# A change to a kernel

A Trainium2 kernel in raw Bass. Each change is traced through the code before it is run; then its result is given, and at the end why.

## The inputs

From the reference program:

~~~python
kernel_name = 'mk_macaron_d2_jaxref_r4_a6fd8c'
~~~

The reference program's inputs, by name, type and shape:

~~~text
L0_attn_hidden_states: float32 [2, 2048, 256]
L0_attn_in_proj_w: float32 [1024, 256]
L0_attn_conv_w: float32 [512, 1, 4]
L0_attn_conv_b: float32 [512]
L0_attn_x_proj_w: float32 [96, 512]
L0_attn_dt_proj_w: float32 [512, 64]
L0_attn_dt_proj_b: float32 [512]
L0_attn_dt_ln_w: float32 [64]
L0_attn_b_ln_w: float32 [16]
L0_attn_c_ln_w: float32 [16]
L0_attn_A_log: float32 [512, 16]
L0_attn_D: float32 [512]
L0_attn_out_proj_w: float32 [256, 512]
L0_ffn_W_exp: float32 [256, 1024]
L0_ffn_b_exp: float32 [1024]
L0_ffn_up_weights: float32 [10, 512, 2, 2]
L0_ffn_up_bias: float32 [1024]
L0_ffn_down_weights: float32 [10, 512, 2, 2]
L0_ffn_W_con: float32 [1024, 256]
L0_ffn_b_con: float32 [256]
L0_ffn_down_bias: float32 [256]
L1_attn_w_qkv: float32 [768, 256]
L1_attn_w_out: float32 [256, 256]
L1_ffn_gate_w: float32 [8, 256]
L1_ffn_fc1_w: float32 [8, 1024, 256]
L1_ffn_fc1_b: float32 [8, 1, 1024]
L1_ffn_fc2_w: float32 [8, 1024, 256]
L1_ffn_fc2_b: float32 [8, 1, 256]
~~~

## The kernel

This version passes the check below. Parts that the changes do not touch are left out, as marked.

~~~python
from contextlib import ExitStack
import concourse.bass as bass
from concourse import mybir
F32 = mybir.dt.float32
BF16 = mybir.dt.bfloat16
F32R = mybir.dt.float32r
I32 = mybir.dt.int32
ALU = mybir.AluOpType
ACT = mybir.ActivationFunctionType
AX = mybir.AxisListType
P = 128
BATCH, SEQ, D = 2, 2048, 256
TOK = BATCH * SEQ
KD = D // P
BLK = 512
NBLK = TOK // BLK
TPB = BLK // P
# ... lines 18 to 20 left out
FH = 1024
FM = FH // P
STAGES = 10
INNER, STATE, TAPS, RANK = 512, 16, 4, 64
IB = INNER // P
XD = RANK + 2 * STATE
HPAD = SEQ + TAPS - 1
HEADS, HD = 16, 16
HPB = P // HD
SPARSE = 64
NSTR = SEQ // SPARSE
QT = SEQ // P
# ... lines 33 to 37 left out
class Room:
    def __init__(self, nc, ctx, tag):
        self.nc, self.ctx, self.tag = nc, ctx, tag
    def sb(self, name, shape, dt=F32):
        return self.ctx.enter_context(self.nc.sbuf_tensor(f"{self.tag}_{name}", shape, dt))
    def ps(self, name, shape, dt=F32):
        return self.ctx.enter_context(self.nc.psum_tensor(f"{self.tag}_{name}", shape, dt))
    def sem(self, name):
        sem = self.nc.alloc_semaphore(f"{self.tag}_{name}")
        Room.sems.append(sem)
        return sem
# ... lines 49 to 59 left out
def low_part(engine, low, x, high):
    return engine.tensor_tensor(low, x, high.bitcast(F32), ALU.subtract)
# ... lines 62 to 105 left out
        xT = [r.sb(f"xT_{part}", [P, KD, n * P], F32R) for part in ("high", "low")]
# ... lines 107 to 111 left out
def fold_block(nc, g, a):
    with ExitStack() as ctx:
# ... lines 114 to 122 left out
        ps = [r.ps(f"ps{i}", [P, BLK]) for i in range(4)]
# ... lines 124 to 126 left out
        w_in = [[r.sem(f"w_{n}_in{b}") for b in range(2)] for n in ("up", "down")]
        dv = r.sem("dv")
        rows = r.sem("rows")
        turned = r.sem("turned")
# ... lines 131 to 174 left out
            nc.vector.tensor_copy(g["w_up"][:], mats[0][0][:]).then_inc(dv, 1)
# ... lines 176 to 201 left out
        def _(pe):
# ... lines 203 to 209 left out
            for m in range(FM):
# ... lines 211 to 215 left out
                if m % 2:
                    t.then_inc(turned, 1)
        @block.scalar
        def _(act):
            for m2 in range(FM // 2):
                act.wait_ge(turned, m2 + 1)
# ... lines 222 to 227 left out
def ffn_block(nc, tag, g, x_in, x_out):
    with ExitStack() as ctx:
# ... lines 230 to 234 left out
        hid_high, hid_low = (r.sb(f"hid_{part}", [P, FM, BLK], F32R) for part in ("high", "low"))
        y = r.sb("y", [P, TPB, D])
        up_w = [r.sb(f"up_{part}", [P, KD, FH], F32R) for part in ("high", "low")]
        down_w = [r.sb(f"down_{part}", [P, FM, D], F32R) for part in ("high", "low")]
        w_high, w_low = r.sem("w_high"), r.sem("w_low")
        h_ps = [r.ps(f"h_ps{i}", [P, BLK]) for i in range(3)]
        y_ps = [r.ps(f"y_ps{i}", [P, BLK])[:, 0:D] for i in range(3)]
        xb_ready, h_ps_ready, hid_ready, low_ready, y_ps_ready, y_ready, stored = (
            r.sem(n) for n in ("xb_ready", "h_ps_ready", "hid_ready", "low_ready", "y_ps_ready", "y_ready", "stored"))
        block = ctx.enter_context(nc.Block())
        LAST = NBLK - 1
        @block.sync
        def _(sp):
            def load(i):
                sp.dma_start(x[:], tiles(x_in, i)).then_inc(s["x_loaded"], 16)
            def store(i):
                sp.wait_ge(y_ready, TPB * (i + 1))
                sp.dma_start(tiles(x_out, i), y[:]).then_inc(stored, 16)
# ... lines 253 to 259 left out
            sp.wait_ge(stored, 16 * NBLK)
        @block.gpsimd
        def _(pool):
            def biased(i):
                pool.wait_ge(s["x_loaded"], 16 * (i + 1))
                pool.wait_ge(y_ready, TPB * i)
                nc.gpsimd.tensor_tensor(xb[:], x[:], g["half_bias"][:].unsqueeze(1).to_broadcast([P, TPB, D]),
                                        ALU.add).then_inc(xb_ready, 1)
# ... lines 268 to 271 left out
        def _(dve):
            def take_y(i):
                dve.wait_ge(xb_ready, i + 1)
                dve.wait_ge(stored, 16 * i)
                for j in range(TPB):
                    dve.wait_ge(y_ps_ready, TPB * i + j + 1)
                    nc.vector.scalar_tensor_tensor(out=y[:, j, :], in0=y_ps[j % 3], scalar=0.5,
                                                   in1=xb[:, j, :], op0=ALU.mult, op1=ALU.add)\
                        .then_inc(y_ready, 1)
            def hid_lows(i):
# ... lines 282 to 292 stand in the diff
                ln_low(nc, dve, i + 1, xT, xT_ps, s)
                take_y(i)
            hid_lows(LAST)
            take_y(LAST)
        @block.scalar
        def _(act):
            def take_xT(i):
                ln_high(nc, act, i, xT, xT_ps, s, h_ps_ready, FM * i)
            def gelu(i):
                act.wait_ge(low_ready, FM * i)
                act.wait_ge(y_ps_ready, TPB * i)
                for m in range(FM):
                    act.wait_ge(h_ps_ready, FM * i + m + 1)
                    for h in (hid_high, hid):
                        nc.scalar.activation(h[:, m, :], h_ps[m % 3][:], ACT.Gelu, bias=g["b_up"][:, m:m + 1],
                                             scale=1.0).then_inc(hid_ready, 1)
            for name, w in (("w_up", up_w), ("w_down", down_w)):
                nc.scalar.copy(w[0][:], g[name][:]).then_inc(w_high, 1)
# ... lines 311 to 316 left out
        def _(pe):
# ... lines 318 to 335 left out
            pe.wait_ge(w_low, 2)
# ... lines 337 to 342 left out
def inproj_block(nc, g, a, x_in, proj_T):
    with ExitStack() as ctx:
# ... lines 345 to 349 left out
        ws = [r.sb(f"w_{part}", [P, KD, 2 * INNER], F32R) for part in ("high", "low")]
        o = [r.sb(f"o{i}", [P, IB, BLK]) for i in range(2)]
        p_ps = [r.ps(f"p_ps{i}", [P, BLK]) for i in range(4)]
        w_in, w_high, w_low, p_ps_ready, o_ready, padded = (
            r.sem(n) for n in ("w_in", "w_high", "w_low", "p_ps_ready", "o_ready", "padded"))
        stored = [r.sem(f"stored{h}") for h in range(2)]
        block = ctx.enter_context(nc.Block())
        LAST = NBLK - 1
# ... lines 358 to 360 left out
        def _(sp):
            out3 = proj_T.rearrange("(k p) t -> p k t", p=P)
            def load(i):
                sp.dma_start(x[:], tiles(x_in, i)).then_inc(s["x_loaded"], 16)
# ... lines 365 to 399 left out
        def _(act):
# ... lines 401 to 413 left out
            nc.scalar.copy(ws[0][:], w[:]).then_inc(w_high, 1)
# ... lines 415 to 420 left out
        def _(pe):
            def project(i):
                pe.wait_ge(s["xT_ready"], KD * (i + 1))
                for m in range(NM):
                    pe.wait_ge(o_ready, NM * i + max(m - 3, 0))
# ... lines 426 to 429 left out
            pe.wait_ge(w_low, 1)
# ... lines 431 to 435 left out
def mamba_block(nc, g, a, x_in, proj_T, bc_T, x_out):
    with ExitStack() as ctx:
# ... lines 438 to 461 left out
        xdT = r.sb("xdT", [XD, BLK])
# ... lines 463 to 476 left out
        s = {n: r.sem(n) for n in names}
        gate_in = [r.sem(f"gate_in{b}") for b in range(2)]
        B_in = [r.sem(f"B_in{b}") for b in range(2)]
        C_in = [r.sem(f"C_in{b}") for b in range(2)]
        block = ctx.enter_context(nc.Block())
        LAST = NBLK - 1
        NORM = 9
        SOFT = 2 * IB + 2
# ... lines 485 to 492 stand in the diff
                eng.wait_ge(s[name], value)
        def all_steps(eng, step, end):
            step(0, 0, True, False)
            with eng.Fori(0, (NBLK - 2) // 2) as i:
                step(i * 2 + 1, 1, False, False)
# ... lines 498 to 502 left out
        def _(sp):
# ... lines 504 to 517 left out
            def store_bc(n):
                sp.wait_ge(s["xdT_ready"], n + 1)
                sp.dma_start(bc_T[:, bass.ds(n * BLK + BLK, BLK)], xdT[RANK:XD, :]).then_inc(s["bc_stored"], 16)
            def store_out(c):
                sp.wait_ge(s["o_ready"], TPB * (c + 1))
                sp.dma_start(tiles(x_out, c), xr[:]).then_inc(s["stored"], 16)
            def step(c):
# ... lines 525 to 536 left out
                if c:
                    store_out(c - 1)
                    sp.wait_ge(s["stored"], 16 * c)
                sp.dma_start(xr[:], tiles(x_in, c)).then_inc(s["x_loaded"], 16)
                if c < LAST:
                    load_quad(c + 1, 1)
            for dst, name in ((conv_w, "conv_w"), (w_x, "x_proj_T"), (w_out, "out_proj_T")):
                sp.dma_start(dst[:], a[name].rearrange("(k p) n -> p k n", p=P)).then_inc(s["w_in"], 16)
            for dst, name in ((conv_b, "conv_b"), (b_dt, "dt_bias"), (skip, "D")):
                sp.dma_start(dst[:], a[name]).then_inc(s["w_in"], 16)
            sp.dma_start(w_dt[:], a["dt_proj_T"]).then_inc(s["w_in"], 16)
            sp.dma_start(ln_w[:], a["xd_ln_w"]).then_inc(s["w_in"], 16)
            sp.dma_start(keep[:], a["keep"]).then_inc(s["w_in"], 16)
# ... lines 550 to 557 left out
            sp.wait_ge(s["stored"], 16 * NBLK)
        @block.gpsimd
        def _(pool):
            def norms(n):
# ... lines 562 to 593 left out
        def _(act):
            def make_u(n, p, half):
                if half == 0:
                    wait(act, "y_ready", FIN * IB * (n - 1))
                for k in (2 * half, 2 * half + 1):
                    act.wait_ge(s["conv_ps_ready"], IB * n + k + 1)
                    nc.scalar.activation(u[p][:, k, :], rot_ps[k % 2][:], ACT.Silu, bias=conv_b[:, k:k + 1],
                                         scale=1.0).then_inc(s["u_ready"], 1)
# ... lines 602 to 606 left out
            def soften(n, p, half):
# ... lines 608 to 616 left out
            def soft_exp(n):
                act.wait_ge(s["softened"], SOFT * n + 2 * IB)
                nc.scalar.activation(soft[:], soft[:], ACT.Exp, scale=-1.0).then_inc(s["softened"], 1)
            def soft_log(n):
                act.wait_ge(s["softened"], SOFT * n + 2 * IB + 1)
                nc.scalar.activation(soft[:], soft[:], ACT.Ln, bias=1.0).then_inc(s["softened"], 1)
            def step(c, q, first, last):
                for gi in range(NG):
# ... lines 625 to 628 left out
                    for m in range(QS):
                        n = quad * QS + m
                        nc.scalar.activation(dA[gi % 2][:, m, :], dt[q][:, k, :], ACT.Exp,
                                             scale=g["neg_A"][:, k, n:n + 1]).then_inc(s["dA_ready"], 1)
# ... lines 633 to 655 left out
        def _(dve):
            def norms(n):
# ... lines 658 to 671 left out
            def scale(n):
# ... lines 673 to 687 left out
            def take_out(c, pair):
# ... lines 689 to 742 left out
        def _(pe):
# ... lines 744 to 762 left out
            def turn(n):
# ... lines 764 to 821 left out
def route_block(nc, tag, g, a, x_in, slots_dram):
    with ExitStack() as ctx:
# ... lines 824 to 859 left out
        def wait(eng, sem, value):
            if not (isinstance(value, int) and value <= 0):
                eng.wait_ge(sem, value)
# ... lines 863 to 992 left out
        def _(pe):
            def turn(i):
# ... lines 995 to 1019 left out
def expert_block(nc, tag, g, a, slots_dram, done_dram):
    with ExitStack() as ctx:
# ... lines 1022 to 1042 left out
        def on(eng, name, value):
# ... lines 1044 to 1063 left out
                sp.dma_start(x[:], tiles(slots_dram, i)).then_inc(s["x_in"], 16)
            def store(i):
                sp.wait_ge(s["y_ready"], TPB * (i + 1))
                sp.dma_start(tiles(done_dram, i), y[:]).then_inc(s["stored"], 16)
# ... lines 1068 to 1086 left out
        def _(pool):
            def split(e, p, n, raw, halves, used, per):
# ... lines 1089 to 1091 left out
                high, low, raw = (t[:].rearrange(flat) for t in (*halves[p], raw))
# ... lines 1093 to 1105 left out
        def _(pe):
            def turn(i):
# ... lines 1108 to 1174 left out
        def _(dve):
# ... lines 1176 to 1179 left out
            def low_hid(i):
                for m in range(EM):
                    dve.wait_ge(s["hid_ready"], 2 * (EM * i + m + 1))
                    low_part(nc.vector, hid_low[:, m, :], hid[:, m, :], hid_high[:, m, :]).then_inc(s["low_ready"], 1)
            def take_y(i, e):
                dve.wait_ge(s["b2_in"], 16 * (e + 1))
                on(dve, "stored", 16 * i)
                for j in range(TPB):
                    dve.wait_ge(s["y_ps_ready"], TPB * i + j + 1)
                    nc.vector.tensor_tensor(y[:, j, :], y_ps[j % 3], b2[:], ALU.add).then_inc(s["y_ready"], 1)
# ... lines 1190 to 1201 left out
def combine_block(nc, tag, g, x_in, done_dram, x_out):
    with ExitStack() as ctx:
# ... lines 1204 to 1207 left out
        x_loaded = [r.sem(f"x_loaded{b}") for b in range(2)]
        stored = [r.sem(f"stored{b}") for b in range(2)]
        fetched = [r.sem(f"fetched{b}") for b in range(NB)]
        added = r.sem("added")
        block = ctx.enter_context(nc.Block())
        @block.sync
        def _(sp):
            def load(i):
                if i >= 2:
                    sp.wait_ge(stored[i % 2], 16 * (i // 2))
                sp.dma_start(x[i % 2][:], tiles(x_in, i)).then_inc(x_loaded[i % 2], 16)
            load(0)
            load(1)
            for i in range(NBLK):
                sp.wait_ge(added, 2 * TPB * (i + 1))
                sp.dma_start(tiles(x_out, i), x[i % 2][:]).then_inc(stored[i % 2], 16)
                if i + 2 < NBLK:
                    load(i + 2)
            for b in range(2):
                sp.wait_ge(stored[b], 16 * (NBLK // 2))
# ... lines 1228 to 1239 left out
        def _(dve):
            for i in range(NT):
# ... lines 1242 to 1244 left out
                for j in range(TOPK):
                    c = j * NT + i
                    if j:
                        dve.wait_ge(added, 2 * i + 1)
                    nc.vector.scalar_tensor_tensor(out=x[b][:, t, :], in0=got[j][i % NB][:],
                                                   scalar=g["share"][:, c:c + 1], in1=x[b][:, t, :],
                                                   op0=ALU.mult, op1=ALU.add).then_inc(added, 1)
# ... lines 1252 to 1258 stand in the diff
        s["minus_half"] = g["minus_half"]
        w = {n: r.sb(n, [P, KD, D]) for n in ("wq_T", "wk_T", "wv_T")}
# ... lines 1261 to 1269 stand in the diff
        LAST = NBLK - 1
# ... lines 1271 to 1276 stand in the diff
            for name, t in w.items():
                sp.dma_start(t[:], a[name].rearrange("(k p) n -> p k n", p=P)).then_inc(w_in, 16)
            for b in range(BATCH):
                for c in range(2 * D // P):
                    sp.dma_start(k_parts[c * P:(c + 1) * P, b * SPAD:b * SPAD + P],
                                 g["zeros"][:, 0:P]).then_inc(pad_stored, 16)
            def store(i, b):
# ... lines 1284 to 1289 stand in the diff
                                .then_inc(stored[n], 16)
            for lo, hi, b in PARTS:
                with sp.Fori(lo, hi) as i:
                    store(i, b)
# ... lines 1294 to 1304 stand in the diff
        @block.vector
        def _(dve):
# ... lines 1307 to 1319 stand in the diff
                low_part(nc.vector, ws[name][1][:], t[:], ws[name][0][:]).then_inc(w_low, 1)
            ln_low(nc, dve, 0, xT, xT_ps, s)
            for lo, hi, b in PARTS:
                with dve.Fori(lo, hi) as i:
                    ln_vector(nc, dve, i + 1, x, xn, stat, mv, s)
                    lows(i)
                    take_v(i, b)
                    ln_low(nc, dve, i + 1, xT, xT_ps, s)
            lows(LAST)
            take_v(LAST, 1)
        @block.scalar
        def _(act):
            def take_xT(i):
                ln_high(nc, act, i, xT, xT_ps, s, v_full, NV * i)
            def take_qk(i, b):
# ... lines 1335 to 1345 stand in the diff
                act.dma_start(x[:], tiles(x_in, i)).then_inc(s["x_loaded"], 16)
            act.wait_ge(w_in, 16 * 3)
            for name, t in w.items():
                nc.scalar.copy(ws[name][0][:], t[:]).then_inc(w_high, 1)
            take_xT(0)
# ... lines 1351 to 1363 left out
        def _(pe):
            def project(i, first):
                pe.wait_ge(s["xT_ready"], KD * (i + 1))
                for m in range(2 * KD):
                    if not first:
                        pe.wait_ge(qk_low, 2 * KD * (i - 1) + m + 1)
# ... lines 1370 to 1374 left out
                for m in range(NV):
                    if not first:
                        pe.wait_ge(v_taken, NV * (i - 1) + m + 1)
                    for j in range(2):
                        c = 2 * m + j
                        for k in range(KD):
                            t = product(nc, v_ps[m][:, j, :], [v[:, k, c * P:(c + 1) * P] for v in xT],
                                        [v[:, k, :] for v in ws["wv_T"]], k == 0, k == KD - 1)
                    t.then_inc(v_full, 1)
            pe.wait_ge(w_low, 3)
            ln_transpose(nc, pe, 0, xn, xT_ps, g["ident"], s)
            project(0, True)
# ... lines 1387 to 1393 stand in the diff
        wo_T = r.sb("wo_T", [P, KD, D])
        hmask = r.sb("hmask", [P, HPB])
        vmask = r.sb("vmask", [P, GH * HD])
        identb = r.sb("identb", [P, P], BF16)
        wmask = r.sb("wmask", [P, 2, 2 * W2], BF16)
        smask = r.sb("smask", [P, QT * NSTR], BF16)
        ones = r.sb("ones", [P, P], BF16)
        xr = r.sb("xr", [P, D])
        q = [r.sb(f"q{b}", [P, KD, P]) for b in range(2)]
# ... lines 1403 to 1409 stand in the diff
        shift_s = r.sb("shift_s", [P, HEADS])
        shift = r.sb("shift", [P, HEADS])
        den = [r.sb(f"den{b}", [P, HEADS]) for b in range(2)]
        den_s = r.sb("den_s", [P, HEADS])
        rden = r.sb("rden", [P, HEADS])
# ... lines 1415 to 1421 stand in the diff
        o = r.sb("o", [P, D])
# ... lines 1423 to 1439 stand in the diff
        def all_tiles(eng, tile):
            for b in range(BATCH):
                tile(b * QT, 0, b)
                with eng.Fori(0, QT // 2 - 1) as i:
                    tile(i * 2 + (b * QT + 1), 1, b)
                    tile(i * 2 + (b * QT + 2), 0, b)
                tile(b * QT + QT - 1, 1, b)
        def is_first(t):
            return isinstance(t, int) and t == 0
        def is_last(t):
            return isinstance(t, int) and t == LAST
        @block.sync
        def _(sp):
            for dst, src in ((hmask[:], a["hmask"]), (identb[:], a["identb"]), (ones[0:1, :], a["ones_row"]),
                             (smask[0:1, :], a["strided_masks"]),
                             (wmask[:].rearrange("p a c -> p (a c)"), a["window_masks"]), (vmask[:], a["vmask"]),
                             (wo_T[:], a["wo_T"].rearrange("(k p) n -> p k n", p=P))):
# ... lines 1457 to 1462 stand in the diff
                        k = k_parts.rearrange("(j o r) t -> o r j t", o=2, r=2 * HD)[o]
                        sp.dma_start(Kw[p][rows, :, :].bitcast(F32), k[:, :, bass.ds(t * P + b * P, W2)]).then_inc(qk_in[p], 16)
                        q3 = q_parts.rearrange("(j o r) t -> o r j t", o=2, r=3 * HD)[o]
                        sp.dma_start(qz[p][rows, :, o, :].bitcast(F32), q3[half * HD:half * HD + 2 * HD, :, bass.ds(t * P, P)])\
                            .then_inc(qk_in[p], 16)
# ... lines 1468 to 1477 stand in the diff
                    load_qk(t + 1, 1 - p, b + 1 if isinstance(t, int) and t % QT == QT - 1 else b)
                wait(sp, "o_ready", t)
                sp.dma_start(xr[:], x_in[bass.ds(t * P, P), :]).then_inc(s["xr_in"], 16)
                if not is_first(t):
                    sp.dma_start(x_out[bass.ds((t - 1) * P, P), :], o[:]).then_inc(s["stored"], 16)
            all_tiles(sp, tile)
            sp.wait_ge(s["o_ready"], NT)
            sp.dma_start(x_out[LAST * P:NT * P, :], o[:]).then_inc(s["stored"], 16)
            sp.wait_ge(s["stored"], 16 * NT)
        @block.gpsimd
        def _(pool):
            for p in range(2):
                nc.gpsimd.memset(qz[p][:].rearrange("p j o q -> p (j o q)").bitcast(F32), 0.0).then_inc(s["zeroed"], 1)
        @block.vector
        def _(dve):
            def strided_keys(b):
                for f in range(KD):
                    keys = qkv["kS"][:, f, b * NSTR:(b + 1) * NSTR]
                    nc.vector.tensor_tensor(Ks[b][:, f, :, :], keys.unsqueeze(1).to_broadcast([P, HPB, NSTR]),
# ... lines 1497 to 1503 stand in the diff
                nc.vector.tensor_reduce(top_s[:], Ss_ps[:].rearrange("p (h k) -> p h k", h=HEADS), AX.X, ALU.max)\
                    .then_inc(s["top_s_ready"], 1)
                dve.wait_ge(s["top_s_ready"], t + 1)
                nc.vector.tensor_scalar(shift_s[:], top_s[:], -0.25, None, ALU.mult).then_inc(s["shift_s_ready"], 1)
            def maxima(t, gr):
                h = slice(gr * GH, (gr + 1) * GH)
                dve.wait_ge(s["S_ready"], t * NGR + gr + 1)
                nc.vector.tensor_reduce(top_w[:, h], S_ps[gr % 2][:], AX.X, ALU.max).then_inc(s["tops"], 1)
                dve.wait_ge(s["tops"], t * NGR + gr + 1)
                dve.wait_ge(s["shift_s_ready"], t + 1)
                wait(dve, "exp_done", GH * ((t - 1) * NGR + gr + 1))
                nc.vector.scalar_tensor_tensor(out=shift[:, h], in0=top_w[:, h], scalar=-0.25, in1=shift_s[:, h],
                                               op0=ALU.mult, op1=ALU.min).then_inc(s["shifts"], 1)
            def shift_strided(t):
                wait(dve, "str_exp", t)
                dve.wait_ge(s["shifts"], (t + 1) * NGR)
                nc.vector.scalar_tensor_tensor(
                    out=str_in[:].rearrange("p (h k) -> p h k", h=HEADS),
# ... lines 1522 to 1532 stand in the diff
                    .then_inc(s["sums"], 1)
                dve.wait_ge(s["sums"], 2 * t + 1)
                dve.wait_ge(s["exp_done"], GH * NGR * (t + 1))
                nc.vector.tensor_tensor(den_s[:], den_s[:], den[p][:], ALU.add).then_inc(s["sums"], 1)
                dve.wait_ge(s["sums"], 2 * t + 2)
                wait(dve, "on_ready", t)
                nc.vector.reciprocal(rden[:], den_s[:]).then_inc(s["dens"], 1)
            def normalise(t):
# ... lines 1541 to 1549 stand in the diff
                dve.wait_ge(s["xr_in"], 16 * (t + 1))
                wait(dve, "stored", 16 * t)
                nc.vector.tensor_tensor(o[:], T_ps[1][:, 0:D], xr[:], ALU.add).then_inc(s["o_ready"], 1)
            dve.wait_ge(s["w_in"], 16 * N_IN)
            for b in range(BATCH):
# ... lines 1555 to 1557 left out
            def tile(t, p, b):
                for gr in range(NGR):
                    if gr < NGR - 1:
                        maxima(t, gr + 1)
                    elif not is_last(t):
                        strided_tops(t + 1)
                        maxima(t + 1, 0)
# ... lines 1565 to 1592 stand in the diff
                wait(act, "turned1", (t - 1) * NGR + gr + 1)
                if gr == 0:
                    wait(act, "dens", t - 1)
                for h in range(GH):
                    hh = gr * GH + h
                    nc.scalar.activation(probs[gr][:, h, :], S_ps[gr % 2][:, h, :], ACT.Exp,
                                         bias=shift[:, hh:hh + 1], scale=0.25,
                                         accum_out=den[p][:, hh:hh + 1]).then_inc(s["exp_done"], 1)
            def exp_strided(t):
                act.wait_ge(s["str_shifted"], t + 1)
# ... lines 1603 to 1613 stand in the diff
                nc.scalar.copy(PTs[:].rearrange("p h c -> p (h c)"), T_ps[1][:]).then_inc(s["PTs_taken"], 1)
            def take_OT(t):
                act.wait_ge(s["O_turned"], t + 1)
                wait(act, "out_ready", t)
                nc.scalar.copy(OT[:].rearrange("p k c -> p (k c)"), T_ps[1][:, 0:D]).then_inc(s["OT_taken"], 1)
            def tile(t, p, b):
                for gr in range(NGR):
                    if not is_first(t):
# ... lines 1622 to 1624 left out
                            take_OT(t - 1)
                    if gr < NGR - 1:
                        exps(t, p, gr + 1)
                    elif not is_last(t):
                        exps(t + 1, 1 - p, 0)
# ... lines 1630 to 1650 stand in the diff
                                 start=True, stop=False, skip_group_check=True)
                for f in range(KD):
                    m = nc.tensor.matmul(Ss_ps[:, f * D:(f + 1) * D], q[p][:, f, :],
# ... lines 1654 to 1663 stand in the diff
                                     wmask[:, 0 if first else 1, :], start=True, stop=False, skip_group_check=True)
                    for h in (2 * h2, 2 * h2 + 1):
                        hh = gr * GH + h
                        m = nc.tensor.matmul(S_ps[gr % 2][:, h, :], qz[p][:, hh // 2, hh % 2, :], Kw[p][:, hh // 2, :],
                                             start=False, stop=True, skip_group_check=True)
                m.then_inc(s["S_ready"], 1)
            def turn_P(t, gr, c):
                if c == 0:
                    pe.wait_ge(s["exp_done"], GH * (t * NGR + gr + 1))
                    wait(pe, "PT0_taken", t * NGR + gr)
                else:
                    wait(pe, "PT1_taken", t * NGR + gr)
                    if gr == 0:
                        wait(pe, "PTs_taken", t)
                    if gr == 2:
                        wait(pe, "o_ready", t)
                for h in range(GH):
                    m = nc.tensor.transpose(T_ps[c][:, h * P:(h + 1) * P], probs[gr][:, h, c * P:(c + 1) * P],
                                            g["ident"][:])
                m.then_inc(s[f"turned{c}"], 1)
            def gather_V(t, b, gr):
                pe.wait_ge(s["PT0_taken"], t * NGR + gr + 1)
                pe.wait_ge(s["PT1_taken"], t * NGR + gr + 1)
                if gr == 0:
                    wait(pe, "on_ready", t)
# ... lines 1689 to 1698 stand in the diff
                pe.wait_ge(s["PT1_taken"], (t + 1) * NGR)
                for gr in range(NGR):
                    m = nc.tensor.transpose(T_ps[1][:, gr * P:(gr + 1) * P], probs_s[:, gr * P:(gr + 1) * P],
                                            g["ident"][:])
                m.then_inc(s["str_turned"], 1)
            def gather_strided(t, b):
# ... lines 1705 to 1711 stand in the diff
                pe.wait_ge(s["on_ready"], t + 1)
                if not last:
                    pe.wait_ge(s["PT1_taken"], (t + 1) * NGR + 2)
                for k in range(KD):
                    m = nc.tensor.transpose(T_ps[1][:, k * P:(k + 1) * P], on[:, k * P:(k + 1) * P], g["ident"][:])
                m.then_inc(s["O_turned"], 1)
            def project_out(t):
                pe.wait_ge(s["OT_taken"], t + 1)
                for k in range(KD):
                    m = nc.tensor.matmul(T_ps[1][:, 0:D], OT[:, k, :], wo_T[:, k, :],
                                         start=(k == 0), stop=(k == KD - 1))
# ... lines 1723 to 1740 stand in the diff
                        turn_strided(t - 1)
                    if gr == 3 and not is_first(t):
                        turn_O(t - 1, False)
                    if turned:
                        turn_P(turned[0], turned[2], 0)
                    if gr == 3 and not is_first(t):
# ... lines 1747 to 1761 left out
            gather_V(LAST, BATCH - 1, NGR - 2)
            turn_P(LAST, NGR - 1, 1)
            turn_strided(LAST)
            gather_V(LAST, BATCH - 1, NGR - 1)
            gather_strided(LAST, BATCH - 1)
            turn_O(LAST, True)
            project_out(LAST)
# ... lines 1769 to 1780 stand in the diff
    Room.sems = []
    a = ins
    stream = [a["x"]] + [scratch(f"x{i}", (TOK, D)) for i in range(1, 6)] + [out.rearrange("b t d -> (b t) d")]
    proj_T = scratch("proj_T", (2 * INNER, BATCH * HPAD))
    bc_T = scratch("bc_T", (2 * STATE, TOK + BLK))
# ... lines 1786 to 1806 left out
def layouts(np, v):
# ... lines 1808 to 1810 left out
    return dict(
        x=v["L0_attn_hidden_states"].reshape(TOK, D),
        w_exp=v["L0_ffn_W_exp"], w_con_T=v["L0_ffn_W_con"].T, b_exp=v["L0_ffn_b_exp"][None],
        up_w=v["L0_ffn_up_weights"].transpose(0, 3, 2, 1).reshape(STAGES, 2 * FH),
        down_w=v["L0_ffn_down_weights"][::-1].transpose(0, 2, 3, 1).reshape(STAGES, 2 * FH),
# ... lines 1816 to 1824 left out
def constants(np):
# ... lines 1826 to 1831 left out
    before = np.where((col >= row) | (col % SPARSE == 0), 0, NEG)
# ... lines 1833 to 1835 left out
    return dict(
# ... lines 1837 to 1842 left out
        vmask=(row // NSTR == np.arange(GH * HD) // HD).astype(f32),
# ... lines 1844 to 1860 left out
~~~

## The check

Each version is built for the chip and then run in the instruction-level simulator with its race detector on. The run must end, and the outputs must be finite and agree with the reference within bounds. A version can fail by a data race, a semaphore race, a deadlock, NaN or inf, wrong values, a read of memory that it has not written, or a refusal by the build. The simulator fills memory that was never written with NaN and refuses most reads of bytes that still belong to an earlier tile.

## Change 1, to the kernel above

~~~diff
--- before.py
+++ after.py
@@ -282,11 +282,12 @@
                 for m in range(FM):
                     dve.wait_ge(hid_ready, 2 * (FM * i + m + 1))
                     low_part(nc.vector, hid_low[:, m, :], hid[:, m, :], hid_high[:, m, :]).then_inc(low_ready, 1)
-            for n, name, w in ((1, "w_up", up_w), (2, "w_down", down_w)):
-                dve.wait_ge(w_high, n)
-                low_part(nc.vector, w[1][:], g[name][:], w[0][:]).then_inc(w_low, 1)
             ln_vector(nc, dve, 0, x, xn, stat, mv, s)
+            dve.wait_ge(w_high, 1)
+            low_part(nc.vector, up_w[1][:], g["w_up"][:], up_w[0][:]).then_inc(w_low, 1)
             ln_low(nc, dve, 0, xT, xT_ps, s)
+            dve.wait_ge(w_high, 2)
+            low_part(nc.vector, down_w[1][:], g["w_down"][:], down_w[0][:]).then_inc(w_low, 1)
             with dve.Fori(0, LAST) as i:
                 ln_vector(nc, dve, i + 1, x, xn, stat, mv, s)
                 hid_lows(i)
@@ -485,8 +486,8 @@
         FIN = 2
         W_IN = 16 * 9
         out_ps = [xd_ps[:].rearrange("p j f -> p (j f)")[:, j * D:(j + 1) * D] for j in range(2)]
-        AT = dict(conv=(0, 1, 3, 4), out=(0, 10), silu=(3, 6), x_proj=5, norms=6, pool_norms=8, scale=7, turn=7,
-                  xdT=9, dt_proj=(8, 9), soften=(10, 11), soft_exp=12, soft_log=12, take_out=(4, 12))
+        AT = dict(conv=(0, 1, 3, 4), out=(2, 10), silu=(3, 6), x_proj=4, norms=6, pool_norms=8, scale=7, turn=7,
+                  xdT=9, dt_proj=(8, 9), soften=(10, 11), soft_exp=11, soft_log=12, take_out=(4, 12))
         proj3 = proj_T.rearrange("(k p) t -> p k t", p=P)
         def wait(eng, name, value):
             if not (isinstance(value, int) and value <= 0):
@@ -1252,7 +1253,7 @@
 SPAD = SEQ + P
 GH = 4
 NGR = HEADS // GH
-def qkv_block(nc, g, a, qkv, x_in, q_parts, k_parts):
+def qkv_block(nc, g, a, qkv, x_in, q_T, q_parts, k_parts):
     with ExitStack() as ctx:
         r = Room(nc, ctx, "qkv")
         x, xn, stat, mv, xT_ps, xT, s = ln_room(r)
@@ -1261,9 +1262,10 @@
         ws = {n: [r.sb(f"{n}_{part}", [P, KD, D], F32R) for part in ("high", "low")] for n in w}
         qk_ps = [r.ps(f"qk_ps{i}", [P, BLK]) for i in range(2 * KD)]
         v_ps = [r.ps(f"v_ps{i}", [P, 2, D]) for i in range(TPB // 2)]
+        q = r.sb("q", [P, KD, BLK])
         high, low = (r.sb(n, [P, 2 * KD, BLK], F32R) for n in ("high", "low"))
         stored = [r.sem(f"{n}_stored") for n in ("q", "k")]
-        pad_stored, qk_low = r.sem("pad_stored"), r.sem("qk_low")
+        pad_stored, qk_low, v_high = (r.sem(n) for n in ("pad_stored", "qk_low", "v_high"))
         w_in, w_high, w_low, qk_full, qk_taken, v_full, v_taken, padded = (
             r.sem(n) for n in ("w_in", "w_high", "w_low", "qk_full", "qk_taken", "v_full", "v_taken", "padded"))
         block = ctx.enter_context(nc.Block())
@@ -1271,6 +1273,7 @@
         BPB = NBLK // BATCH
         PARTS = [(0, BPB, 0), (BPB, LAST, 1)]
         NV = TPB // 2
+        STORES = (3 * KD + 1, 2 * KD)
         @block.sync
         def _(sp):
             sp.dma_start(x[:], tiles(x_in, 0)).then_inc(s["x_loaded"], 16)
@@ -1284,6 +1287,9 @@
                 for n, dram, pad, order in ((0, q_parts, 0, (high, low, high)), (1, k_parts, (b + 1) * P, (high, low))):
                     sp.wait_ge(qk_low, 2 * KD * i + (n + 1) * KD)
                     rows = dram.rearrange("(f h s d) t -> f s h d t", f=KD, s=len(order), d=HD)
+                    if n == 0:
+                        sp.dma_start(q_T.rearrange("(f p) t -> p f t", p=P)[:, :, bass.ds(i * BLK, BLK)], q[:])\
+                            .then_inc(stored[0], 16)
                     for f in range(KD):
                         for j, part in enumerate(order):
                             sp.dma_start(rows[f, j][:, :, bass.ds(i * BLK + pad, BLK)], part[:, n * KD + f, :].bitcast(F32))\
@@ -1294,11 +1300,12 @@
             store(LAST, 1)
             sp.wait_ge(pad_stored, 16 * BATCH * 2 * D // P)
             for n in range(2):
-                sp.wait_ge(stored[n], 16 * NBLK * KD * (3 - n))
+                sp.wait_ge(stored[n], 16 * NBLK * STORES[n])
         @block.gpsimd
         def _(pool):
             for b in range(BATCH):
-                nc.gpsimd.memset(qkv["v"][:, b * (QT + 1), :], 0.0).then_inc(padded, 1)
+                nc.gpsimd.memset(qkv["v"][:, b * (QT + 1)].rearrange("p h s d -> p (h s d)").bitcast(F32), 0.0)\
+                    .then_inc(padded, 1)
             with pool.Fori(0, NBLK) as i:
                 ln_gpsimd(nc, pool, i, mv, s)
             pool.wait_ge(padded, BATCH)
@@ -1307,13 +1314,16 @@
             def lows(i):
                 for m in range(2 * KD):
                     dve.wait_ge(qk_taken, 2 * KD * i + m + 1)
-                    dve.wait_ge(stored[m // KD], 16 * KD * (3 - m // KD) * i)
+                    dve.wait_ge(stored[m // KD], 16 * STORES[m // KD] * i)
                     low_part(nc.vector, low[:, m, :], qk_ps[m][:], high[:, m, :]).then_inc(qk_low, 1)
             def take_v(i, b):
                 for m in range(NV):
                     dve.wait_ge(v_full, NV * i + m + 1)
-                    nc.vector.tensor_copy(qkv["v"][:, bass.ds(i * TPB + (b + 1 + 2 * m), 2), :], v_ps[m][:])\
-                        .then_inc(v_taken, 1)
+                    v = v_ps[m][:].rearrange("p t (h d) -> p t h d", d=HD)
+                    both = qkv["v"][:, bass.ds(i * TPB + (b + 1 + 2 * m), 2)]
+                    nc.vector.tensor_copy(both[:, :, :, 0, :], v).then_inc(v_high, 1)
+                    dve.wait_ge(v_high, NV * i + m + 1)
+                    low_part(nc.vector, both[:, :, :, 1, :], v, both[:, :, :, 0, :]).then_inc(v_taken, 1)
             ln_vector(nc, dve, 0, x, xn, stat, mv, s)
             dve.wait_ge(w_high, 3)
             for name, t in w.items():
@@ -1335,11 +1345,12 @@
                 for m in range(2 * KD):
                     act.wait_ge(qk_full, 2 * KD * i + m + 1)
                     if m < KD:
-                        nc.scalar.copy(qkv["qT"][:, m, bass.ds(i * BLK, BLK)], qk_ps[m][:])
+                        act.wait_ge(stored[0], 16 * STORES[0] * i)
+                        nc.scalar.copy(q[:, m, :], qk_ps[m][:])
                     else:
                         nc.scalar.copy(qkv["kS"][:, m - KD, bass.ds(i * (BLK // SPARSE), BLK // SPARSE)],
                                        qk_ps[m][:, 0:BLK:SPARSE])
-                    act.wait_ge(stored[m // KD], 16 * KD * (3 - m // KD) * i)
+                    act.wait_ge(stored[m // KD], 16 * STORES[m // KD] * i)
                     nc.scalar.copy(high[:, m, :], qk_ps[m][:]).then_inc(qk_taken, 1)
             def load_x(i):
                 act.wait_ge(s["ln"], LN_OPS * i)
@@ -1387,7 +1398,7 @@
             with pe.Fori(1, NBLK) as i:
                 ln_transpose(nc, pe, i, xn, xT_ps, g["ident"], s)
                 project(i, False)
-def attend_block(nc, g, a, qkv, q_parts, k_parts, x_in, x_out):
+def attend_block(nc, g, a, qkv, q_T, q_parts, k_parts, x_in, x_out):
     with ExitStack() as ctx:
         r = Room(nc, ctx, "att")
         W2 = 2 * P
@@ -1403,7 +1414,7 @@
         qz = [r.sb(f"qz{b}", [P, HEADS // 2, 2, P], F32R) for b in range(2)]
         Kw = [r.sb(f"Kw{b}", [P, HEADS // 2, W2], F32R) for b in range(2)]
         Ks = [r.sb(f"Ks{b}", [P, KD, HPB, NSTR]) for b in range(BATCH)]
-        vrows = [r.sb(f"vrows{b}", [P, NGR, GH * HD]) for b in range(BATCH)]
+        vrows = r.sb("vrows", [P, HEADS, 2, HD])
         Vs = [r.sb(f"Vs{b}", [P, NGR, GH * HD]) for b in range(BATCH)]
         top_s = r.sb("top_s", [P, HEADS])
         top_w = r.sb("top_w", [P, HEADS])
@@ -1415,7 +1426,8 @@
         probs = [r.sb(f"probs{b}", [P, GH, W2]) for b in range(NGR)]
         str_in = r.sb("str_in", [P, HEADS * NSTR])
         probs_s = r.sb("probs_s", [P, HEADS * NSTR])
-        PT = [r.sb(f"PT{b}", [P, 2, GH, P]) for b in range(2)]
+        PT = [r.sb(f"PT{b}", [P, 2, GH, P], F32R) for b in range(2)]
+        PT_low = [r.sb(f"PT_low{b}", [P, 2, GH, P], F32R) for b in range(2)]
         PTs = r.sb("PTs", [P, NGR, P])
         on = r.sb("on", [P, D])
         OT = r.sb("OT", [P, KD, P])
@@ -1423,17 +1435,17 @@
         S_ps = [r.ps(f"S_ps{b}", [P, GH, W2]) for b in range(2)]
         Ss_ps = r.ps("Ss_ps", [P, BLK])
         T_ps = [r.ps(f"T_ps{b}", [P, BLK]) for b in range(2)]
-        O_ps = r.ps("O_ps", [P, BLK])
-        names = ("w_in vrows_in Ks_ready Vs_ready q_ready zeroed Ss_ready S_ready top_s_ready shift_s_ready "
-                 "tops shifts exp_done str_shifted str_exp str_turned PTs_taken turned0 turned1 PT0_taken "
-                 "PT1_taken PV_done O_ready sums dens on_ready O_turned OT_taken out_ready o_ready xr_in "
+        O_ps = r.ps("O_ps", [P, HEADS, 2, HD])
+        names = ("w_in vrows_in Ks_ready Vs_ready Vs_sum zeroed Ss_ready S_ready top_s_ready shift_s_ready "
+                 "tops shifts exp_done str_shifted str_exp str_turned PTs_taken turned0 turned1 PT0_high "
+                 "PT1_high PT0_taken PT1_taken O_sum PV_done O_ready sums dens on_ready O_turned OT_taken out_ready o_ready xr_in "
                  "stored").split()
         s = {n: r.sem(n) for n in names}
         qk_in = [r.sem(f"qk_in{b}") for b in range(2)]
         block = ctx.enter_context(nc.Block())
         LAST = NT - 1
         N_IN = 7
-        QK_IN = 16 * 8
+        QK_IN = 16 * 9
         def wait(eng, name, value):
             if not (isinstance(value, int) and value <= 0):
                 eng.wait_ge(s[name], value)
@@ -1457,6 +1469,8 @@
                 sp.dma_start(dst, src).then_inc(s["w_in"], 16)
             def load_qk(t, p, b):
                 wait(sp, "S_ready", NGR * (t - 1))
+                sp.dma_start(q[p][:], q_T.rearrange("(f p) t -> p f t", p=P)[:, :, bass.ds(t * P, P)])\
+                    .then_inc(qk_in[p], 16)
                 for o in range(2):
                     for half in range(2):
                         rows = slice(o * 64 + half * 32, o * 64 + half * 32 + 32)
@@ -1468,10 +1482,12 @@
             sp.wait_ge(s["zeroed"], 2)
             load_qk(0, 0, 0)
             for b in range(BATCH):
+                wait(sp, "Vs_sum", b)
                 for c in range(GH):
                     for h in range(2):
-                        dst = vrows[b][c * NSTR + h:(c + 1) * NSTR:2, :, :].rearrange("p g d -> p (g d)")
-                        sp.dma_start(dst, qkv["v"][h * SPARSE:h * SPARSE + 1, b * (QT + 1) + 1:(b + 1) * (QT + 1), :])\
+                        dst = vrows[c * NSTR + h:(c + 1) * NSTR:2].rearrange("p g s d -> p (g s d)")
+                        src = qkv["v"][h * SPARSE:h * SPARSE + 1, b * (QT + 1) + 1:(b + 1) * (QT + 1)]
+                        sp.dma_start(dst, src.rearrange("p t g s d -> p t (g s d)").bitcast(F32))\
                             .then_inc(s["vrows_in"], 16)
             def tile(t, p, b):
                 if not is_last(t):
@@ -1497,7 +1513,11 @@
                                             hmask[:].unsqueeze(2).to_broadcast([P, HPB, NSTR]), ALU.mult)\
                         .then_inc(s["Ks_ready"], 1)
             def strided_values(b):
-                nc.vector.tensor_tensor(Vs[b][:], vrows[b][:], vmask[:].unsqueeze(1).to_broadcast([P, NGR, GH * HD]),
+                dve.wait_ge(s["vrows_in"], 16 * GH * 2 * (b + 1))
+                nc.vector.tensor_tensor(Vs[b][:].rearrange("p g (h d) -> p (g h) d", d=HD), vrows[:, :, 0, :],
+                                        vrows[:, :, 1, :], ALU.add).then_inc(s["Vs_sum"], 1)
+                dve.wait_ge(s["Vs_sum"], b + 1)
+                nc.vector.tensor_tensor(Vs[b][:], Vs[b][:], vmask[:].unsqueeze(1).to_broadcast([P, NGR, GH * HD]),
                                         ALU.mult).then_inc(s["Vs_ready"], 1)
             def strided_tops(t):
                 dve.wait_ge(s["Ss_ready"], t + 1)
@@ -1522,11 +1542,12 @@
                     in0=Ss_ps[:].rearrange("p (h k) -> p h k", h=HEADS), scalar=0.25,
                     in1=shift[:].unsqueeze(2).to_broadcast([P, HEADS, NSTR]),
                     op0=ALU.mult, op1=ALU.add).then_inc(s["str_shifted"], 1)
-            def take_PT0(t, gr):
-                dve.wait_ge(s["turned0"], t * NGR + gr + 1)
-                wait(dve, "PV_done", t * NGR + gr - 1)
-                nc.vector.tensor_copy(PT[gr % 2][:, 0].rearrange("p h c -> p (h c)"), T_ps[0][:])\
-                    .then_inc(s["PT0_taken"], 1)
+            def lows(t, gr):
+                for c in range(2):
+                    dve.wait_ge(s[f"PT{c}_high"], t * NGR + gr + 1)
+                    wait(dve, "PV_done", t * NGR + gr - 1)
+                    low_part(nc.vector, PT_low[gr % 2][:, c].rearrange("p h c -> p (h c)"), T_ps[c][:],
+                             PT[gr % 2][:, c].rearrange("p h c -> p (h c)")).then_inc(s[f"PT{c}_taken"], 1)
             def denominators(t, p):
                 dve.wait_ge(s["str_exp"], t + 1)
                 nc.vector.tensor_reduce(den_s[:], probs_s[:].rearrange("p (h k) -> p h k", h=HEADS), AX.X, ALU.add)\
@@ -1541,9 +1562,12 @@
                 dve.wait_ge(s["O_ready"], t + 1)
                 dve.wait_ge(s["dens"], t + 1)
                 wait(dve, "O_turned", t)
-                nc.vector.tensor_tensor(on[:].rearrange("p (h d) -> p h d", h=HEADS),
-                                        O_ps[:, 0:D].rearrange("p (h d) -> p h d", h=HEADS),
-                                        rden[:].unsqueeze(2).to_broadcast([P, HEADS, HD]), ALU.mult)\
+                heads = on[:].rearrange("p (h d) -> p h d", h=HEADS)
+                nc.vector.tensor_copy(heads, O_ps[:, :, 0, :]).then_inc(s["O_sum"], 1)
+                dve.wait_ge(s["O_sum"], 2 * t + 1)
+                nc.vector.tensor_tensor(heads, O_ps[:, :, 1, :], heads, ALU.add).then_inc(s["O_sum"], 1)
+                dve.wait_ge(s["O_sum"], 2 * t + 2)
+                nc.vector.tensor_tensor(heads, heads, rden[:].unsqueeze(2).to_broadcast([P, HEADS, HD]), ALU.mult)\
                     .then_inc(s["on_ready"], 1)
             def output(t):
                 dve.wait_ge(s["out_ready"], t + 1)
@@ -1565,28 +1589,24 @@
                     if gr == 2:
                         shift_strided(t)
                         if is_first(t):
-                            dve.wait_ge(s["vrows_in"], 16 * BATCH * GH * 2)
                             for seq in range(BATCH):
                                 strided_values(seq)
+                    if gr == 3 and not is_first(t):
+                        output(t - 1)
                     if gr:
-                        take_PT0(t, gr - 1)
+                        lows(t, gr - 1)
                     elif not is_first(t):
-                        take_PT0(t - 1, NGR - 1)
+                        lows(t - 1, NGR - 1)
                         denominators(t - 1, 1 - p)
                     if gr == 1 and not is_first(t):
                         normalise(t - 1)
-                    if gr == 3 and not is_first(t):
-                        output(t - 1)
             all_tiles(dve, tile)
-            take_PT0(LAST, NGR - 1)
+            lows(LAST, NGR - 1)
             denominators(LAST, 1)
             normalise(LAST)
             output(LAST)
         @block.scalar
         def _(act):
-            def take_q(t, p):
-                wait(act, "Ss_ready", t - 1)
-                nc.scalar.copy(q[p][:], qkv["qT"][:, :, bass.ds(t * P, P)]).then_inc(s["q_ready"], 1)
             def exps(t, p, gr):
                 act.wait_ge(s["shifts"], t * NGR + gr + 1)
                 wait(act, "turned0", (t - 1) * NGR + gr + 1)
@@ -1603,11 +1623,11 @@
                 wait(act, "str_turned", t)
                 wait(act, "dens", t)
                 nc.scalar.activation(probs_s[:], str_in[:], ACT.Exp).then_inc(s["str_exp"], 1)
-            def take_PT1(t, gr):
-                act.wait_ge(s["turned1"], t * NGR + gr + 1)
+            def high(t, gr, c):
+                act.wait_ge(s[f"turned{c}"], t * NGR + gr + 1)
                 wait(act, "PV_done", t * NGR + gr - 1)
-                nc.scalar.copy(PT[gr % 2][:, 1].rearrange("p h c -> p (h c)"), T_ps[1][:])\
-                    .then_inc(s["PT1_taken"], 1)
+                nc.scalar.copy(PT[gr % 2][:, c].rearrange("p h c -> p (h c)"), T_ps[c][:])\
+                    .then_inc(s[f"PT{c}_high"], 1)
             def take_PTs(t):
                 act.wait_ge(s["str_turned"], t + 1)
                 wait(act, "O_ready", t)
@@ -1630,21 +1650,21 @@
                     if gr == 2:
                         exp_strided(t)
                     if gr:
-                        take_PT1(t, gr - 1)
+                        high(t, gr - 1, 0)
+                        high(t, gr - 1, 1)
                     elif not is_first(t):
-                        take_PT1(t - 1, NGR - 1)
-                    if gr == 0 and not is_last(t):
-                        take_q(t + 1, 1 - p)
-            take_q(0, 0)
+                        high(t - 1, NGR - 1, 0)
+                        high(t - 1, NGR - 1, 1)
             exps(0, 0, 0)
             all_tiles(act, tile)
-            take_PT1(LAST, NGR - 1)
+            high(LAST, NGR - 1, 0)
+            high(LAST, NGR - 1, 1)
             take_PTs(LAST)
             take_OT(LAST)
         @block.tensor
         def _(pe):
-            def scores_strided(t, p, b):
-                pe.wait_ge(s["q_ready"], t + 1)
+            def scores_strided(t, p, b, half):
+                pe.wait_ge(qk_in[p], QK_IN * (half + 1))
                 wait(pe, "str_shifted", t)
                 nc.tensor.matmul(Ss_ps[:], ones[0:1, :], smask[0:1, bass.ds((t - b * QT) * NSTR, NSTR)]
                                  .unsqueeze(1).to_broadcast([1, HEADS, NSTR]),
@@ -1654,10 +1674,8 @@
                                          Ks[b][:, f, :, :].rearrange("p h k -> p (h k)"),
                                          start=False, stop=True, skip_group_check=True)
                 m.then_inc(s["Ss_ready"], 1)
-            def scores(t, p, b, half, gr):
+            def scores(t, p, b, gr):
                 first = isinstance(t, int) and t % QT == 0
-                if gr == 0:
-                    pe.wait_ge(qk_in[p], QK_IN * (half + 1))
                 wait(pe, "exp_done", GH * (t * NGR + gr - 1))
                 for h2 in range(2):
                     nc.tensor.matmul(S_ps[gr % 2][:, 2 * h2:2 * h2 + 2, :].rearrange("p h c -> p (h c)"), identb[:],
@@ -1689,10 +1707,11 @@
                 for c in range(2):
                     for h in range(GH):
                         hh = gr * GH + h
-                        m = nc.tensor.matmul(O_ps[:, hh * HD:(hh + 1) * HD], PT[gr % 2][:, c, h, :],
-                                             qkv["v"][:, bass.ds(t + (b + c), 1), hh * HD:(hh + 1) * HD]
-                                             .rearrange("p a d -> p (a d)"),
-                                             start=(gr == 0 and c == 0 and h == 0), stop=False, skip_group_check=True)
+                        v = qkv["v"][:, bass.ds(t + (b + c), 1), hh, :, :].rearrange("p a s d -> p (a s d)")
+                        nc.tensor.matmul(O_ps[:, hh, :, :].rearrange("p s d -> p (s d)"), PT[gr % 2][:, c, h, :], v,
+                                         start=(gr == 0 and c == 0 and h == 0), stop=False, skip_group_check=True)
+                        m = nc.tensor.matmul(O_ps[:, hh, 0, :], PT_low[gr % 2][:, c, h, :], v[:, 0:HD],
+                                             start=False, stop=False, skip_group_check=True)
                 m.then_inc(s["PV_done"], 1)
             def turn_strided(t):
                 pe.wait_ge(s["str_exp"], t + 1)
@@ -1705,7 +1724,7 @@
                 pe.wait_ge(s["PTs_taken"], t + 1)
                 pe.wait_ge(s["Vs_ready"], BATCH)
                 for gr in range(NGR):
-                    m = nc.tensor.matmul(O_ps[:, gr * GH * HD:(gr + 1) * GH * HD], PTs[:, gr, :], Vs[b][:, gr, :],
+                    m = nc.tensor.matmul(O_ps[:, gr * GH:(gr + 1) * GH, 0, :], PTs[:, gr, :], Vs[b][:, gr, :],
                                          start=False, stop=True, skip_group_check=True)
                 m.then_inc(s["O_ready"], 1)
             def turn_O(t, last):
@@ -1723,18 +1742,18 @@
                 m.then_inc(s["out_ready"], 1)
             pe.wait_ge(s["w_in"], 16 * N_IN)
             pe.wait_ge(s["Ks_ready"], KD * BATCH)
-            scores_strided(0, 0, 0)
-            scores(0, 0, 0, 0, 0)
+            scores_strided(0, 0, 0, 0)
+            scores(0, 0, 0, 0)
             def tile(t, p, b, half):
                 last = is_last(t)
                 prev_b = b - 1 if isinstance(t, int) and t % QT == 0 else b
                 next_b = b + 1 if isinstance(t, int) and t % QT == QT - 1 else b
                 for gr in range(NGR):
                     if gr < NGR - 1:
-                        scores(t, p, b, half, gr + 1)
+                        scores(t, p, b, gr + 1)
                     elif not last:
-                        scores_strided(t + 1, 1 - p, next_b)
-                        scores(t + 1, 1 - p, next_b, half + p, 0)
+                        scores_strided(t + 1, 1 - p, next_b, half + p)
+                        scores(t + 1, 1 - p, next_b, 0)
                     before = [(t, b, gr - n) if gr >= n else (t - 1, prev_b, gr - n + NGR) for n in (1, 2)]
                     turned, used = [None if is_first(t) and gr < n else v for n, v in zip((1, 2), before)]
                     if gr == 1 and not is_first(t):
@@ -1769,12 +1788,12 @@
 def attention(nc, g, a, x_in, x_out):
     with ExitStack() as ctx:
         r = Room(nc, ctx, "qkv_out")
-        qkv = dict(qT=r.sb("qT", [P, KD, TOK]), kS=r.sb("kS", [P, KD, BATCH * NSTR]),
-                   v=r.sb("v", [P, BATCH * (QT + 1), D]))
+        qkv = dict(kS=r.sb("kS", [P, KD, BATCH * NSTR]), v=r.sb("v", [P, BATCH * (QT + 1), HEADS, 2, HD], F32R))
+        q_T = nc.dram_tensor("q_T", (D, TOK), F32).ap()
         q_parts = nc.dram_tensor("q_parts", (3 * D, TOK), F32).ap()
         k_parts = nc.dram_tensor("k_parts", (2 * D, BATCH * SPAD), F32).ap()
-        qkv_block(nc, g, a, qkv, x_in, q_parts, k_parts)
-        attend_block(nc, g, a, qkv, q_parts, k_parts, x_in, x_out)
+        qkv_block(nc, g, a, qkv, x_in, q_T, q_parts, k_parts)
+        attend_block(nc, g, a, qkv, q_T, q_parts, k_parts, x_in, x_out)
 def macaron_program(nc, out, ins):
     def scratch(name, shape):
         return nc.dram_tensor(name, shape, F32).ap()
~~~

### Trace

1. Hunks in order.
 - ffn: DVE `low_part` for `w_up` moves after `ln_vector(0)`, and for `w_down` after `ln_low(0)`; touches `w_high`, `w_low`.
 - mamba: `AT` gets `out=(2, 10)`, `x_proj=4`, `soft_exp=11`.
 - qkv: new SBUF `q`, DRAM `q_T`, `v_high`, `STORES=(7, 4)`; `v` is split into high and low.
 - attend: `q[p]` comes by DMA; `vrows` becomes a single buffer; `PT` is F32R plus `PT_low`; `O_ps` is `[P,16,2,16]`; `high` (ACT) and `lows` (DVE) replace the takes; `output` moves earlier; `QK_IN` is 16*9.
 - attention: `qT` goes and `v` doubles.

2. ffn. ACT still issues both copies first, raising `w_high` to 1 and then 2. DVE waits for 1, then 2, before each subtraction, so both operands exist. Question: can `pe.wait_ge(w_low, 2)` now be circular? DVE's second increment follows `ln_low(0)`, which needs ACT's `ln_high`, which needs PE's transpose of block 0. If that transpose stands after the wait, the engines stop. The PE lines on both sides are left out. In qkv the visible order is wait and then `ln_transpose(0)`, which would be circular here. However, ffn's DVE loop is peeled as `Fori(0, LAST)` plus a `LAST` tail. A PE mirror of that (loop head, up, transpose, down, up, down) takes just the six unseen lines after the wait, which would put `ln_transpose(0)` ahead of it. That is only a hint, so this place stays open as a risk.

3. mamba. `out_ps` aliases `xd_ps`. `out` for pair 0 at 2 still precedes `take_out` at 4; pair 1 keeps 10 and 12. `x_proj` at 4 now shares a slot with that `take_out` and precedes `silu` at 6. It already preceded it at 5, so the cross-engine wait has the same direction, one slot longer. `soft_exp` at 11 follows the second soften at 11 or waits for it: `softened >= SOFT*n + 2*IB`. If it came before that soften in the same ACT slot, it would block itself. The order inside ACT's step is left out, so nothing printed shows a failure or excludes one.

4. qkv `q`. ACT waits `stored[0] >= 112*i`, copies `qk_ps[m]` into `q[:, m, :]`, then copies `high` with `qk_taken`. The q copy has no increment of its own. The SP store waits `qk_low >= 4i+2`; DVE's low for m=1 waited for `qk_taken >= 4i+2`, set by the later ACT copy. The Trainium skill's PSUM page calls the ScalarE queue strict FIFO and says engine-attached updates fire on completion, so the later completion covers the earlier copy if FIFO extends to completion. The page does not spell out writes landing, so a small race risk remains.

5. `stored` counts. Per block, n=0 issues one q DMA plus 2*3 parts, 7 in all, and n=1 issues 2*2 = 4. At i=0 all waits are 0; at i=3 the q waits are 336; the end waits 16*8*7 = 896 and 16*8*4 = 512. Each wait demands the full total of issued DMAs, so no partial count satisfies it. `q_T` is complete before attend starts.

6. v. Index `i*4 + b+1+2m`: i=0 writes 1..4, i=3 (b=0) 13..16, i=4 (b=1) 18..21, i=7 30..33. The pads are 0 and 17, so all 34 are written. DVE copies the high part, waits `v_high >= 2i+m+1`, then subtracts into slot 1; `v_taken` follows both PSUM reads. The subtraction has one PSUM input, and GpSimd's memset is on SBUF.

7. Space. `v` is 34*512*4 = 69632 bytes against 34816+32768 before, +2048. qkv adds 4096; attend adds 8192 for `PT_low` and nothing for `vrows`. The printed attend buffers are far from 208 KiB. PSUM in attend: `S_ps` 4 banks, `Ss_ps` 1, `T_ps` 2, `O_ps` 16*2*16*4 = 2048 bytes, 1; 8 banks in all. Four net semaphores are added against the hardware's 256; the total cannot be formed.

8. `q[p]` loads. Nine DMAs per load make 144. `scores_strided` waits `144*(half+1)` and always runs before `scores(...,0)`, so the wait removed from `scores` is covered. Refilling for tile t waits `S_ready >= 4(t-1)`, meaning tile t-2's scores are finished; its strided matmuls stand earlier on PE, and the TensorE page says matmuls complete in program order.

9. `vrows`. SP loads b=0 (8 DMAs, 128), then waits `Vs_sum >= 1`. DVE in tile 0, gr 2, waits 128, adds, raises `Vs_sum` to 1, waits for it, and multiplies in place. SP then loads b=1 and DVE waits 256. Before that point DVE needs only tile 0's scores, which `load_qk(0)` already supplied, so SP's pause is not circular.

10. `T_ps` and `PT`. ACT `high` waits `turned{c}`; DVE `lows` waits `PT{c}_high`; PE's next turn waits `PT{c}_taken`, now raised by DVE. Thus ACT, DVE and PE use each bank in turn. Both writers wait `PV_done >= 4t+gr-1`, protecting the two-deep buffers. `gather_V` waits both taken counts, which imply the high parts.

11. Does DVE's new dependence on bank 1 deadlock?
 - At gr 3, `turn_P(t,2,1)` waits `o_ready >= t`. `output(t-1)` now precedes `lows(t,2)`, so that closes. `turn_O(t-1)` needs `PT1_taken >= 4t+2`, given by `lows(t,1)` at gr 2.
 - At gr 1, `turn_P(t,0,1)` waits `PTs_taken >= t`, from ACT. The ACT and PE lines that place it are partly left out; the printed DVE order adds no back edge.
 - At gr 0, `exps(t,1)` needs `maxima(t,1)`, which DVE runs before `lows(t-1,3)`.
 - In the tail, the two `high` calls precede `take_PTs`, and `turn_strided(LAST)` waits `PT1_taken`, from `lows(LAST,3)`.

12. `O_ps` accumulation. The first matmul of a tile has `start` and clears the bank's bits. Head hh writes 32 columns, clear, so overwritten; the `PT_low` matmul then adds to the first 16, and c=1 adds to both. The strided product adds into slot 0. Slot 0 plus slot 1 is Phigh*vhigh + Plow*vhigh + strided + Phigh*vlow, as intended. The strided output has 4*16 = 64 columns for a 64-column moving operand; `Ss_ps` already pairs a 2-D output with a 3-D operand.

13. `normalise` waits `O_ready`, copies slot 0, waits `O_sum` 2t+1, adds slot 1 (one PSUM input), waits 2t+2, and scales. `on_ready` follows all `O_ps` reads and gates `gather_V` at gr 0. The old `on` is guarded by `O_turned`.

14. Weighing: the attention rewrite holds in every printed line. Its riskiest new access is the DMA read of `q`, closed by `sp.wait_ge(qk_low, 2 * KD * i + (n + 1) * KD)` through `qk_taken`. The open risks are the unseen ffn PE order around `w_low` and the mamba slot order, both of which would appear as a deadlock. The forecast is a pass, with a deadlock as the likeliest alternative.

Verdict before the run: it passes the check (chance of passing: 64 in 100).

### Result

The version passed the check.

## Why change 1 passed

A near version deadlocked:

~~~text
DeadlockException: Deadlock detected!
simulate(): machine quiescent with 13 timeline(s) still parked — deadlock:
  Core 0: DVE waits for ACT, ACT waits for PE, PE waits for DVE.
  The program has branches, so an instruction said to be still to come may never run.
  Core 0: DVE is stuck at I-11156 (EventSemaphore, just before kernel.py:61): att_PT1_high (Sem189) is 6 and must be >= 7. ACT I-11827 (TensorCopy, kernel.py:1629) adds 1 on each pass of its loop, and ACT is stuck in that loop at I-11892; 28 more instructions would add to it.
[cut]
~~~

From that version to this one:

~~~diff
--- before.py
+++ after.py
@@ -1592,4 +1592,6 @@
                             for seq in range(BATCH):
                                 strided_values(seq)
+                    if gr == 3 and not is_first(t):
+                        output(t - 1)
                     if gr:
                         lows(t, gr - 1)
@@ -1599,6 +1601,4 @@
                     if gr == 1 and not is_first(t):
                         normalise(t - 1)
-                    if gr == 3 and not is_first(t):
-                        output(t - 1)
             all_tiles(dve, tile)
             lows(LAST, NGR - 1)
~~~

The easiest break is bank `T_ps[1]`, now turned by PE, copied by ACT's `high` and read by DVE's `lows`. DVE must therefore wait for a turn that itself waits on DVE.

For group 2, `turn_P` with c=1 has `if gr == 2: wait(pe, "o_ready", t)`, because the bank holds the previous tile's projected output until `output(t-1)` reads it. ACT's `high(t, 2, 1)` waits for that turn, and `lows(t, 2)` waits for `PT1_high`. The call `output(t - 1)` under `if gr == 3 and not is_first(t)` comes before `lows(t, gr - 1)`, so `o_ready` rises first. Its own wait, `out_ready`, needs `turn_O(t-1)`. That needs `PT1_taken` at 4t+2, given by `lows(t, 1)` one group earlier.

The near version placed `output(t - 1)` after `lows`. Its message has DVE waiting for `att_PT1_high` to reach 7 while it is 6. With t*4+gr+1 = 7, that is `lows(1, 2)`. DVE waits for ACT, ACT for PE, PE for DVE; PE's semaphore is cut from the message; the only call moved, `output`, raises `o_ready` alone, and `turn_P(1, 2, 1)` waits for it to reach 1.

Before the change `output` could stand last, because DVE's `take_PT0` needed only bank 0. The rule comes from the code's waits, and the message confirms the cycle.

The trace in hindsight. The forecast was right. Step 11 decided it: it paired `turn_P(t,2,1)`'s wait on `o_ready` with `output(t-1)` standing before `lows(t,2)`.

Step 9 is false in "DVE needs only tile 0's scores": before `strided_values`, DVE also runs `lows(0, 0)`, which needs `exps`, the turns and both `high` copies of group 0. All belong to tile 0, so there is still no cycle.

Steps 2 and 3 rested on left-out lines, and step 2 guessed a peeled PE loop. The pass shows no deadlock from the ffn `w_low` wait or the mamba slots. By those steps' own arguments, block 0's transpose then stands before the `w_low` wait and the second soften before `soft_exp`; the rest of the order stays unseen. Step 11's `PTs_taken` item also leaned on unseen lines. Step 4's doubt about the `q` copy raised no race in the simulator; the chip was not run.

To carry over. When an engine gains a wait on a buffer that also carries the previous tile's result, check that the call on that engine which frees the buffer stands before the new wait, and that the freeing call's own waits are met by earlier work.
